# Reordering of the last two tiles across the tensor and vector engines, with the final half-row store moved to the scalar queue

A Trainium2 kernel in raw Bass, reviewed for correctness before it was run.

## The reference

~~~python
import numpy as np
import jax
import jax.numpy as jnp
def _softmax(x, axis=-1):
    return jax.nn.softmax(x, axis=axis)
def _gelu(x):
    return jax.nn.gelu(x, approximate=True)
def _silu(x):
    return jax.nn.silu(x)
def _sigmoid(x):
    return jax.nn.sigmoid(x)
def _layernorm(x, axis=-1, eps=1e-05):
    m = jnp.mean(x, axis=axis, keepdims=True)
    v = jnp.var(x, axis=axis, keepdims=True)
    return (x - m) / jnp.sqrt(v + eps)
def _scatter_add(tgt, idx, src, axis=0):
    return tgt.at[idx].add(src)
def _segment_sum(src, seg, n):
    return jax.ops.segment_sum(src, seg, n)
kernel_name = 'mk_adaln_ffn_d1_seqx_r8_29704f'
def setup_inputs(seed: int=0):
    np.random.seed(seed)
    _w = jnp.asarray
    def _rec_inputs():
        import jax
        import jax.numpy as jnp
        _rk = jax.random.key(seed)
        x = -0.000125 + 0.9999 * jax.random.normal(jax.random.fold_in(_rk, 1), (128, 32, 512), jnp.float32)
        _lenS = 32 - jax.random.randint(jax.random.fold_in(_rk, 7), (128,), 0, max(1, 32 // 4) + 1, jnp.int32)
        _lenS2 = 32 - jax.random.randint(jax.random.fold_in(_rk, 8), (128,), 0, max(1, 32 // 4) + 1, jnp.int32)
        cond_128 = 0.0061147 + 1.02565 * jax.random.normal(jax.random.fold_in(_rk, 11), (128, 128), jnp.float32)
        fside_S_0 = -0.022604 + 0.987366 * jax.random.normal(jax.random.fold_in(_rk, 12), (32,), jnp.float32)
        return (x, cond_128, fside_S_0)
    x, cond_128, fside_S_0 = _rec_inputs()
    def _L0_cond_setup():
        import jax, jax.numpy as jnp
        import numpy as np
        from jax import lax
        N, C_IN, L = (32, 32, 512)
        C_OUT, K, GROUPS = (32, 9, 4)
        C_DIM, PAD, STRIDE = (128, 4, 1)
        key = jax.random.key(seed)
        k1, k2, k3, k4, k5 = jax.random.split(key, 5)
        x = jax.random.normal(k1, (N, C_IN, L), dtype=jnp.float32)
        c = jax.random.normal(k2, (N, C_DIM), dtype=jnp.float32)
        weight = jax.random.normal(k3, (C_OUT, C_IN // GROUPS, K), dtype=jnp.float32)
        c_weight = jax.random.normal(k4, (C_OUT, C_DIM), dtype=jnp.float32)
        bias = jax.random.normal(k5, (C_OUT,), dtype=jnp.float32)
        return {'x': x, 'c': c, 'weight': weight, 'c_weight': c_weight, 'bias': bias}
    _L0_cond_all = _L0_cond_setup()
    _L0_cond_in = {k: v for k, v in _L0_cond_all.items() if k in ('weight', 'c_weight')}
    del _L0_cond_all
    def _L0_ffn_setup():
        import jax, jax.numpy as jnp
        import numpy as np
        SCALING = 32.0 / 16.0
        key = jax.random.key(seed)
        ks = jax.random.split(key, 7)
        B, T, D, O, R, E = (4, 256, 512, 512, 16, 8)
        x = jax.random.normal(ks[0], (B, T, D), dtype=jnp.float32)
        base_W = jax.random.normal(ks[1], (O, D), dtype=jnp.float32) * D ** (-0.5)
        base_b = jax.random.normal(ks[2], (O,), dtype=jnp.float32) * 0.01
        router_W = jax.random.normal(ks[3], (2 * E - 1, D), dtype=jnp.float32) * D ** (-0.5)
        router_b = jax.random.normal(ks[4], (2 * E - 1,), dtype=jnp.float32) * 0.01
        A = jax.random.normal(ks[5], (E, R, D), dtype=jnp.float32) * D ** (-0.5)
        Bm = jax.random.normal(ks[6], (E, O, R), dtype=jnp.float32) * R ** (-0.5)
        assigned_idx = 0
        others = [i for i in range(E) if i != assigned_idx]
        expert_map = jnp.array([assigned_idx] * E + others, dtype=jnp.int32)
        return {'x': x, 'base_W': base_W, 'base_b': base_b, 'router_W': router_W, 'router_b': router_b, 'A': A, 'B': Bm, 'expert_map': expert_map}
    _L0_ffn_all = _L0_ffn_setup()
    _L0_ffn_in = {k: v for k, v in _L0_ffn_all.items() if k in ('base_W', 'base_b', 'router_W', 'router_b', 'A', 'B', 'expert_map')}
    del _L0_ffn_all
    return {'x': x, 'cond_128': cond_128, 'fside_S_0': fside_S_0, 'L0_cond_weight': _L0_cond_in['weight'], 'L0_cond_c_weight': _L0_cond_in['c_weight'], 'L0_ffn_base_W': _L0_ffn_in['base_W'], 'L0_ffn_base_b': _L0_ffn_in['base_b'], 'L0_ffn_router_W': _L0_ffn_in['router_W'], 'L0_ffn_router_b': _L0_ffn_in['router_b'], 'L0_ffn_A': _L0_ffn_in['A'], 'L0_ffn_B': _L0_ffn_in['B'], 'L0_ffn_expert_map': _L0_ffn_in['expert_map']}
def reference(x, cond_128, fside_S_0, L0_cond_weight, L0_cond_c_weight, L0_ffn_base_W, L0_ffn_base_b, L0_ffn_router_W, L0_ffn_router_b, L0_ffn_A, L0_ffn_B, L0_ffn_expert_map):
    import jax
    import jax.numpy as jnp
    def _L0_cond_ref(x, c, weight, c_weight, bias):
        import jax, jax.numpy as jnp
        import numpy as np
        from jax import lax
        N, C_IN, L = (32, 32, 512)
        C_OUT, K, GROUPS = (32, 9, 4)
        C_DIM, PAD, STRIDE = (128, 4, 1)
        out = lax.conv_general_dilated(x, weight, window_strides=(STRIDE,), padding=[(PAD, PAD)], dimension_numbers=('NCH', 'OIH', 'NCH'), feature_group_count=GROUPS)
        ctx = jnp.einsum('nd,od->no', c, c_weight)
        out = out + ctx[:, :, None] + bias[None, :, None]
        return out
    def _L0_ffn_ref(x, base_W, base_b, router_W, router_b, A, B, expert_map):
        import jax, jax.numpy as jnp
        import numpy as np
        SCALING = 32.0 / 16.0
        E = A.shape[0]
        base_out = jnp.einsum('btd,od->bto', x, base_W) + base_b
        logits = jnp.einsum('btd,nd->btn', x, router_W) + router_b
        probs = jax.nn.softmax(logits, axis=-1)
        topk_p, topk_i = jax.lax.top_k(probs, E)
        mapped = expert_map[topk_i]
        onehot = (mapped[..., None] == jnp.arange(E)).astype(x.dtype)
        w = jnp.einsum('btk,btke->bte', topk_p, onehot)
        h = jnp.einsum('btd,erd->bter', x, A)
        lora = jnp.einsum('bter,eor->bto', h * w[..., None], B) * SCALING
        return base_out + lora
    x = x + _L0_ffn_ref(_L0_cond_ref(x, cond_128, L0_cond_weight, L0_cond_c_weight, fside_S_0), L0_ffn_base_W, L0_ffn_base_b, L0_ffn_router_W, L0_ffn_router_b, L0_ffn_A, L0_ffn_B, L0_ffn_expert_map)
    return x
_drawn_inputs = setup_inputs
def setup_inputs(seed=0):
    import zlib
    import numpy as np
    out = dict(_drawn_inputs(seed))
    spreads = {}
    factors = {'L0_ffn_base_b': 64.0, 'L0_ffn_router_b': 49.948}
    for name, (base, spread) in spreads.items():
        noise = np.random.default_rng([zlib.crc32(name.encode()), seed]).standard_normal(out[name].shape)
        drawn = base * np.exp(spread * noise) if base else spread * noise
        out[name] = jnp.asarray(drawn.astype(out[name].dtype))
    for name, factor in factors.items():
        out[name] = (out[name] * factor).astype(out[name].dtype)
    return out
~~~

## The kernel before

This version passed the check below.

~~~python
from contextlib import ExitStack
import concourse.bass as bass
from concourse import mybir
F32 = mybir.dt.float32
BF16 = mybir.dt.bfloat16
F32R = mybir.dt.float32r
I32 = mybir.dt.int32
ALU = mybir.AluOpType
ACT = mybir.ActivationFunctionType
AX_X = mybir.AxisListType.X
P = 128
N, C, L = 128, 32, 512
TAPS, GROUPS, PAD = 9, 4, 4
E, R = 8, 16
ROUTES = 2 * E - 1
TOP = E
LORA_SCALE = 32.0 / 16.0
LOWEST = -3.0e38
Q = P // C
TILES = N // Q
HALVES = 2
CH = C // HALVES
PAIR = 2 * Q
BP = P // CH
M = L // BP
MI = M + 1
BLOCKS = 2
MK = M // 2
TERMS = 3
START = 2
RUNS = BP // 2
HR = E * R
FRONT = HR + ROUTES + 1
WIDE = FRONT + L
BANK = 512
HALF = L // 2
XRING = 4
URING = 4
FIRST_UNIT = START * HALVES
UNROLL = 4
WARM_UP, WARM_BETWEEN, WARM_END = 9, 7, 4
def build(nc, x_start, x_even, x_odd, x_rows, conv_w, cond, wide_w, up_w, biases, expert_map, out):
    ctx = ExitStack()
    with ctx:
        def sb(name, shape, dt=F32):
            return ctx.enter_context(nc.sbuf_tensor(name, shape, dt))
        def pb(name, shape):
            return ctx.enter_context(nc.psum_tensor(name, shape, F32))
        def sem(name):
            return ctx.enter_context(nc.semaphore(name))
        conv_sb = sb("conv_sb", [P, HALVES, BLOCKS, P])
        conv_sum = sb("conv_sum", [P, HALVES, P])
        conv_hi = sb("conv_hi", [P, HALVES, BLOCKS + 1, P], F32R)
        conv_lo = sb("conv_lo", [P, HALVES, BLOCKS + 1, P], F32R)
        cond_in_sb = sb("cond_in_sb", [P, N + HALVES * P + HALVES])
        cond_t_sb = cond_in_sb[:, 0:N]
        cond_w_sb = cond_in_sb[:, N:N + HALVES * P].rearrange("p (h q) -> p h q", h=HALVES)
        conv_b_sb = cond_in_sb[:, N + HALVES * P:]
        cond_sb = sb("cond_sb", [P, HALVES, N])
        wide_sb = sb("wide_sb", [P, RUNS, WIDE])
        wide_hi = sb("wide_hi", [P, RUNS, WIDE], F32R)
        wide_lo = sb("wide_lo", [P, RUNS, WIDE], F32R)
        biases_sb = sb("biases_sb", [P, L + ROUTES])
        base_b_sb = biases_sb[:, 0:L]
        router_b_sb = biases_sb[:, L:]
        up_sb = sb("up_sb", [P, L])
        up_hi = sb("up_hi", [P, L], F32R)
        up_lo = sb("up_lo", [P, L], F32R)
        map_i = sb("map_i", [P, ROUTES], I32)
        map_f = sb("map_f", [P, ROUTES])
        is_expert = sb("is_expert", [P, E, ROUTES])
        ident = sb("ident", [P, P])
        zeros = sb("zeros", [P, L], BF16)
        zero_exp = sb("zero_exp", [P, 1])
        x_in = [sb(f"x_in{i}", [P, HALVES, PAIR, MI]) for i in range(START)]
        x_hi = [sb(f"x_hi{i}", [P, HALVES, PAIR, MI], F32R) for i in range(START)]
        x_lo = [sb(f"x_lo{i}", [P, HALVES, PAIR, MI], F32R) for i in range(START)]
        even = [sb(f"even{i}", [P, PAIR, MK + 1]) for i in range(URING)]
        terms = [sb(f"terms{i}", [P, TERMS, PAIR, MK]) for i in range(URING)]
        terms_hi = [sb(f"terms_hi{i}", [P, TERMS, PAIR, MK], F32R) for i in range(2)]
        terms_lo = [sb(f"terms_lo{i}", [P, TERMS, PAIR, MK], F32R) for i in range(2)]
        common = sb("common", [P, PAIR, MK])
        y_rows = [sb(f"y_rows{i}", [P, HALVES, PAIR, M]) for i in range(2)]
        xr = [sb(f"xr{i}", [P, L]) for i in range(XRING)]
        y = [sb(f"y{i}", [P, RUNS, P]) for i in range(2)]
        y_hi = [sb(f"y_hi{i}", [P, RUNS, P], F32R) for i in range(2)]
        y_lo = [sb(f"y_lo{i}", [P, RUNS, P], F32R) for i in range(2)]
        logits = [sb(f"logits{i}", [P, ROUTES]) for i in range(2)]
        minus_best = [sb(f"minus_best{i}", [P, 1]) for i in range(2)]
        top = [sb(f"top{i}", [P, TOP]) for i in range(2)]
        exps = [sb(f"exps{i}", [P, ROUTES]) for i in range(2)]
        total = [sb(f"total{i}", [P, 1]) for i in range(2)]
        inv = [sb(f"inv{i}", [P, 1]) for i in range(2)]
        spread = [sb(f"spread{i}", [P, E, ROUTES]) for i in range(2)]
        expert_w = [sb(f"expert_w{i}", [P, E]) for i in range(2)]
        hw = [sb(f"hw{i}", [P, E * R]) for i in range(2)]
        hw_hi = [sb(f"hw_hi{i}", [P, P], F32R) for i in range(2)]
        hw_lo = [sb(f"hw_lo{i}", [P, P], F32R) for i in range(2)]
        conv_banks = pb("conv_banks", [P, 2, BANK])
        conv_ps = conv_banks[:, :, :].rearrange("p h (n m) -> p h n m", m=M)
        own_ps = conv_banks[:, 0, :].rearrange("p (a n k) -> p a n k", a=2, k=MK)
        common_ps = conv_banks[:, 1, 0:PAIR * MK].rearrange("p (n k) -> p n k", k=MK)
        hwt_bank = pb("hwt_bank", [P, BANK])
        hwt_ps = hwt_bank[:, 0:P]
        odd_bank = pb("odd_bank", [P, BANK])
        odd_ps = odd_bank[:, 0:PAIR * MK].rearrange("p (n k) -> p n k", k=MK)
        wide_ps = [pb(f"wide_ps{i}", [P, 2, BANK]) for i in range(2)]
        first_ps = wide_ps[0][:, :, 0:Q * M].rearrange("p h (n m) -> p h n m", m=M)
        cond_ps = odd_bank[:, 0:HALVES * N].rearrange("p (h n) -> p h n", h=HALVES)
        conv_w_in = sem("conv_w_in")
        cond_in = sem("cond_in")
        wide_in = [sem(f"wide_in{i}") for i in range(RUNS // 2)]
        up_in = sem("up_in")
        biases_in = sem("biases_in")
        map_in = sem("map_in")
        zeros_ready = sem("zeros_ready")
        conv_hi_ready = sem("conv_hi_ready")
        conv_lo_ready = sem("conv_lo_ready")
        conv_summed = sem("conv_summed")
        conv_sum_hi_ready = sem("conv_sum_hi_ready")
        conv_sum_lo_ready = sem("conv_sum_lo_ready")
        x_first_in = sem("x_first_in")
        x_second_in = sem("x_second_in")
        x_third_in = sem("x_third_in")
        x_hi_first = sem("x_hi_first")
        x_hi_ready = sem("x_hi_ready")
        x_lo_first = sem("x_lo_first")
        first_done = sem("first_done")
        y_rows_first = sem("y_rows_first")
        cond_summed = sem("cond_summed")
        cond_biased = sem("cond_biased")
        wide_hi_ready = sem("wide_hi_ready")
        wide_lo_ready = sem("wide_lo_ready")
        up_hi_ready = sem("up_hi_ready")
        up_lo_ready = sem("up_lo_ready")
        map_ready = sem("map_ready")
        ident_zeroed = sem("ident_zeroed")
        ident_ready = sem("ident_ready")
        terms_loaded = [sem(f"terms_loaded{i}") for i in range(URING)]
        xr_loaded = [sem(f"xr_loaded{i}") for i in range(XRING)]
        stored = [sem(f"stored{i}") for i in range(XRING)]
        odd_ready = sem("odd_ready")
        differences_ready = sem("differences_ready")
        terms_hi_ready = sem("terms_hi_ready")
        terms_lo_ready = sem("terms_lo_ready")
        common_done = sem("common_done")
        common_ready = sem("common_ready")
        conv_done = sem("conv_done")
        y_rows_ready = sem("y_rows_ready")
        y_ready = sem("y_ready")
        y_hi_ready = sem("y_hi_ready")
        y_lo_ready = sem("y_lo_ready")
        front_done = sem("front_done")
        linear_done = sem("linear_done")
        logits_ready = sem("logits_ready")
        top_ready = sem("top_ready")
        best_ready = sem("best_ready")
        exps_ready = sem("exps_ready")
        inv_ready = sem("inv_ready")
        rest_ready = sem("rest_ready")
        weight_ready = sem("weight_ready")
        spread_ready = sem("spread_ready")
        expert_w_ready = sem("expert_w_ready")
        hw_ready = sem("hw_ready")
        hwt_done = sem("hwt_done")
        hw_hi_ready = sem("hw_hi_ready")
        hw_lo_ready = sem("hw_lo_ready")
        out_done = sem("out_done")
        xr_biased = sem("xr_biased")
        out_added = sem("out_added")
        def steps_of(eng, step):
            for t in range(UNROLL):
                step(t, t, t // 2)
            with eng.Fori(1, TILES // UNROLL - 2) as group:
                for k in range(UNROLL):
                    step(group * UNROLL + k, k, group * (UNROLL // 2) + k // 2)
            for t in range(TILES - 2 * UNROLL, TILES + 1):
                step(t, t % UNROLL, t // 2)
        def from_tile(t, least):
            return not isinstance(t, int) or t >= least
        def up_to_tile(t, most):
            return not isinstance(t, int) or t <= most
        def unit_of(k, p, ahead):
            pairs = (k % 2 + ahead) // 2
            return (k + ahead) % 2, p + pairs, (k // 2 + pairs) % 2
        def split_wide(eng, ops, runs):
            for r in runs:
                eng.wait_ge(wide_hi_ready, r + 1)
                ops.tensor_tensor(wide_lo[:, r, :], wide_sb[:, r, :],
                                  wide_hi[:, r, :].bitcast(F32), ALU.subtract)\
                    .then_inc(wide_lo_ready, 1)
        def sums_of(t, k):
            if isinstance(t, int) and t >= TILES - 2:
                return conv_banks[:, :, :] if t == TILES - 2 else wide_ps[0][:, :, :]
            return wide_ps[k % 2][:, :, :]
        def linear_sums(t, k):
            flat = sums_of(t, k).rearrange("p b n -> p (b n)")
            return flat[:, FRONT:FRONT + 2 * (BANK - FRONT)]\
                .rearrange("p (b n) -> p b n", b=2)[:, :, 0:HALF]
        def rest_of(t, k):
            return sums_of(t, k)[:, 0, FRONT + HALF:FRONT + HALF + ROUTES]
        def weight_of(t, k):
            return sums_of(t, k)[:, 0, FRONT + HALF + 2 * E:FRONT + HALF + 2 * E + ROUTES]
        block = ctx.enter_context(nc.Block())
        @block.sync
        def _(sync):
            sync.dma_start(x_in[0][:, :, 0:Q, :], x_start[0, :, :, 0:Q, :])\
                .then_inc(x_first_in, 16)
            sync.dma_start(cond_in_sb[:, :], cond).then_inc(cond_in, 16)
            sync.dma_start(x_in[0][:, :, Q:, :], x_start[0, :, :, Q:, :]).then_inc(x_second_in, 16)
            for r in range(0, RUNS, 2):
                sync.dma_start(wide_sb[:, r:r + 2, :], wide_w[:, r:r + 2, :])\
                    .then_inc(wide_in[r // 2], 16)
            sync.dma_start(x_in[1][:, :, :, :], x_start[1]).then_inc(x_third_in, 16)
            def load_terms(u, i):
                sync.dma_start(even[i][:, :, :], x_even[u]).then_inc(terms_loaded[i], 16)
                sync.dma_start(terms[i][:, TERMS - 1, :, :], x_odd[u])\
                    .then_inc(terms_loaded[i], 16)
            load_terms(0, 0)
            sync.dma_start(up_sb[:, :], up_w).then_inc(up_in, 16)
            load_terms(1, 1)
            sync.dma_start(xr[0][:, :], x_rows[0]).then_inc(xr_loaded[0], 16)
            load_terms(2, 2)
            sync.dma_start(xr[1][:, :], x_rows[1]).then_inc(xr_loaded[1], 16)
            load_terms(3, 3)
            def step(t, k, p):
                if from_tile(t, 2):
                    sync.wait_ge(out_added, t - 1)
                    sync.dma_start(out[t - 2], xr[(k - 2) % XRING][:, :])\
                        .then_inc(stored[(k - 2) % XRING], 16)
                if from_tile(t, 1) and up_to_tile(t, TILES - 2):
                    i = (k + 1) % XRING
                    if from_tile(t, 3):
                        sync.wait_ge(stored[i], (t - 3 - i) * 4 + 16)
                    sync.dma_start(xr[i][:, :], x_rows[t + 1]).then_inc(xr_loaded[i], 16)
                if up_to_tile(t, TILES - 9):
                    sync.wait_ge(terms_lo_ready, t + 1)
                    load_terms(t + 8 - FIRST_UNIT, k % URING)
            steps_of(sync, step)
            last = (TILES - 1) % XRING
            for b in range(2):
                columns = slice(b * HALF, (b + 1) * HALF)
                sync.wait_ge(out_added, TILES + b)
                sync.dma_start(out[TILES - 1, :, columns], xr[last][:, columns])\
                    .then_inc(stored[last], 16)
            for i in range(XRING):
                sync.wait_ge(stored[i], 16 * (TILES // XRING + (1 if i == last else 0)))
        @block.scalar
        def _(act):
            act.dma_start(conv_sb[:, :, :, :], conv_w).then_inc(conv_w_in, 16)
            act.wait_ge(zeros_ready, 1)
            nc.scalar.activation(zero_exp[:, :], zeros[:, 0:1], ACT.Exp)
            act.wait_ge(conv_w_in, 16)
            for h in range(HALVES):
                nc.scalar.activation(conv_hi[:, h, 0:BLOCKS, :], conv_sb[:, h, :, :], ACT.Copy)\
                    .then_inc(conv_hi_ready, 1)
            act.wait_ge(conv_summed, 1)
            nc.scalar.activation(conv_hi[:, :, BLOCKS, :], conv_sum[:, :, :], ACT.Copy)\
                .then_inc(conv_sum_hi_ready, 1)
            act.wait_ge(x_second_in, 16)
            nc.scalar.activation(x_hi[0][:, :, Q:, :], x_in[0][:, :, Q:, :], ACT.Copy)\
                .then_inc(x_hi_ready, 1)
            def wide_high(runs):
                for r in runs:
                    act.wait_ge(wide_in[r // 2], 16)
                    nc.scalar.activation(wide_hi[:, r, :], wide_sb[:, r, :], ACT.Copy)\
                        .then_inc(wide_hi_ready, 1)
            def exponentials(t, k):
                act.wait_ge(best_ready, t + 1)
                nc.scalar.activation(exps[k % 2][:, :], logits[k % 2][:, :], ACT.Exp,
                                     bias=minus_best[k % 2][:, 0:1],
                                     accum_out=total[k % 2][:, :]).then_inc(exps_ready, 1)
            def odd_up(u, i):
                act.wait_ge(terms_loaded[i], ((u - FIRST_UNIT - i) // URING + 1) * 32
                            if isinstance(u, int) else (u - FIRST_UNIT - i) * 8 + 32)
                if from_tile(u, FIRST_UNIT + 1):
                    act.wait_ge(differences_ready, u - FIRST_UNIT)
                nc.scalar.copy(odd_ps, terms[i][:, TERMS - 1, :, :]).then_inc(odd_ready, 1)
            def terms_high(u, i):
                act.wait_ge(differences_ready, u - FIRST_UNIT + 1)
                if from_tile(u, FIRST_UNIT + 2):
                    act.wait_ge(conv_done, u - 3)
                nc.scalar.activation(terms_hi[i % 2][:, :, :, :], terms[i][:, :, :, :], ACT.Copy)\
                    .then_inc(terms_hi_ready, 1)
            def y_high(t, k):
                act.wait_ge(y_ready, t + 1)
                if from_tile(t, 2):
                    act.wait_ge(linear_done, t - 1)
                nc.scalar.activation(y_hi[k % 2][:, :, :], y[k % 2][:, :, :], ACT.Copy)\
                    .then_inc(y_hi_ready, 1)
            def hw_high(t, k):
                if from_tile(t, 2):
                    act.wait_ge(out_done, t - 1)
                act.wait_ge(hwt_done, t + 1)
                nc.scalar.activation(hw_hi[k % 2][:, :], hwt_ps, ACT.Copy)\
                    .then_inc(hw_hi_ready, 1)
            wide_high(range(RUNS // 2))
            y_high(0, 0)
            wide_high(range(RUNS // 2, RUNS))
            act.wait_ge(x_third_in, 16)
            nc.scalar.activation(x_hi[1][:, :, :, :], x_in[1][:, :, :, :], ACT.Copy)\
                .then_inc(x_hi_ready, 1)
            y_high(1, 1)
            odd_up(FIRST_UNIT, 0)
            act.wait_ge(up_in, 16)
            nc.scalar.activation(up_hi[:, :], up_sb[:, :], ACT.Copy, scale=LORA_SCALE)\
                .then_inc(up_hi_ready, 1)
            terms_high(FIRST_UNIT, 0)
            odd_up(FIRST_UNIT + 1, 1)
            def step(t, k, p):
                if from_tile(t, 1) and up_to_tile(t, TILES - 2):
                    y_high(t + 1, k + 1)
                if from_tile(t, 1):
                    hw_high(t - 1, k - 1)
                if up_to_tile(t, TILES - 1):
                    exponentials(t, k)
                if up_to_tile(t, TILES - 6):
                    terms_high(t + 5, (k + 1) % URING)
                if up_to_tile(t, TILES - 7):
                    odd_up(t + 6, (k + 2) % URING)
            steps_of(act, step)
        @block.gpsimd
        def _(pool):
            nc.gpsimd.memset(zeros[:, :], 0.0).then_inc(zeros_ready, 1)
            nc.gpsimd.memset(ident[:, :], 0.0).then_inc(ident_zeroed, 1)
            pool.wait_ge(ident_zeroed, 1)
            nc.gpsimd.affine_select(out=ident[:, :], in_=ident[:, :], compare_op=ALU.not_equal,
                                    fill=1.0, base=0, pattern=[[-1, P]], channel_multiplier=1)\
                .then_inc(ident_ready, 1)
            pool.dma_start(map_i[:, :], expert_map.partition_broadcast(P)).then_inc(map_in, 16)
            pool.wait_ge(conv_w_in, 16)
            nc.gpsimd.tensor_tensor(conv_sum[:, :, :], conv_sb[:, :, 0, :], conv_sb[:, :, 1, :],
                                    ALU.add).then_inc(conv_summed, 1)
            pool.wait_ge(conv_sum_hi_ready, 1)
            nc.gpsimd.tensor_tensor(conv_lo[:, :, BLOCKS, :], conv_sum[:, :, :],
                                    conv_hi[:, :, BLOCKS, :].bitcast(F32), ALU.subtract)\
                .then_inc(conv_sum_lo_ready, 1)
            pool.dma_start(biases_sb[:, :], biases.partition_broadcast(P)).then_inc(biases_in, 16)
            def bias_rows(t, k):
                pool.wait_ge(xr_loaded[k], (t - k) * 4 + 16)
                nc.gpsimd.tensor_tensor(xr[k][:, :], xr[k][:, :], base_b_sb[:, :], ALU.add)\
                    .then_inc(xr_biased, 1)
            def terms_low(u, i):
                pool.wait_ge(terms_hi_ready, u - FIRST_UNIT + 1)
                nc.gpsimd.tensor_tensor(terms_lo[i % 2][:, :, :, :], terms[i][:, :, :, :],
                                        terms_hi[i % 2][:, :, :, :].bitcast(F32), ALU.subtract)\
                    .then_inc(terms_lo_ready, 1)
            def y_low(t, k):
                pool.wait_ge(y_hi_ready, t + 1)
                nc.gpsimd.tensor_tensor(y_lo[k % 2][:, :, :], y[k % 2][:, :, :],
                                        y_hi[k % 2][:, :, :].bitcast(F32), ALU.subtract)\
                    .then_inc(y_lo_ready, 1)
            split_wide(pool, nc.gpsimd, range(1))
            y_low(0, 0)
            pool.wait_ge(map_in, 16)
            nc.gpsimd.tensor_copy(map_f[:, :], map_i[:, :]).then_inc(map_ready, 1)
            pool.wait_ge(map_ready, 1)
            for e in range(E):
                nc.gpsimd.tensor_scalar(is_expert[:, e, :], map_f[:, :], float(e), None,
                                        ALU.is_equal).then_inc(map_ready, 1)
            y_low(1, 1)
            terms_low(FIRST_UNIT, 0)
            pool.wait_ge(biases_in, 16)
            def step(t, k, p):
                if up_to_tile(t, TILES - 1):
                    bias_rows(t, k)
                if from_tile(t, 1) and up_to_tile(t, TILES - 2):
                    y_low(t + 1, k + 1)
                if up_to_tile(t, TILES - 6):
                    terms_low(t + 5, (k + 1) % URING)
            steps_of(pool, step)
        @block.tensor
        def _(pe):
            def keep_warm(bank, count):
                for n in range(count):
                    nc.tensor.matmul(bank, zeros[:, 0:P], zeros[:, :], start=True, stop=True)
            def conv_first(sums, i, h, first, last):
                n = 0
                for w, a in ((conv_hi, x_hi), (conv_lo, x_hi), (conv_hi, x_lo)):
                    for b in range(BLOCKS):
                        mm = nc.tensor.matmul(sums, w[:, h, b, :],
                                              a[i][:, h, first:last, b:b + M], start=n == 0,
                                              stop=n == 3 * BLOCKS - 1)
                        n += 1
                return mm
            def conv_second_pair(h):
                pe.wait_ge(x_lo_first, h + 3)
                if h == 0:
                    pe.wait_ge(y_rows_first, 2 * HALVES)
                conv_first(conv_ps[:, h, :, :], 1, h, 0, PAIR).then_inc(conv_done, 1)
            def conv(t, k, p):
                i, h = k % 2, k % 2
                if not from_tile(t, 1):
                    pe.wait_ge(conv_sum_lo_ready, 1)
                pe.wait_ge(y_rows_ready, t + 2)
                pe.wait_ge(terms_lo_ready, t + 1)
                for j in (TERMS - 1, 0, 1):
                    sums = common_ps if j == TERMS - 1 else own_ps[:, j, :, :]
                    for w, a in ((conv_hi, terms_hi), (conv_lo, terms_hi), (conv_hi, terms_lo)):
                        mm = nc.tensor.matmul(sums, w[:, h, j, :], a[i][:, j, :, :],
                                              start=w is conv_hi and a is terms_hi,
                                              stop=a is terms_lo)
                    if j == TERMS - 1:
                        mm.then_inc(common_done, 1)
                mm.then_inc(conv_done, 1)
            FRONT_BANK, NEXT_BANK = 0, 1
            HIGH, W_REST, Y_REST = (y_hi, wide_hi), (y_hi, wide_lo), (y_lo, wide_hi)
            def linear(t, k, runs, banks=(FRONT_BANK, NEXT_BANK),
                       products=(HIGH, W_REST, Y_REST), last=(RUNS - 1, Y_REST)):
                for r in runs:
                    for product in products:
                        a, w = product
                        for b in banks:
                            columns = (0, FRONT + HALF) if b == FRONT_BANK else (FRONT + HALF, WIDE)
                            mm = nc.tensor.matmul(
                                sums_of(t, k)[:, b, 0:columns[1] - columns[0]], a[k % 2][:, r, :],
                                w[:, r, columns[0]:columns[1]],
                                start=r == 0 and product is HIGH,
                                stop=r == last[0] and product is last[1])
                return mm
            def turn_hw(t, k):
                if not from_tile(t, 1):
                    pe.wait_ge(ident_ready, 1)
                pe.wait_ge(hw_ready, t + 1)
                nc.tensor.transpose(hwt_ps, hw[k % 2][:, :], ident[:, :])\
                    .then_inc(hwt_done, 1)
            def up(t, k, groups=((FRONT_BANK, NEXT_BANK),)):
                if not from_tile(t, 1):
                    pe.wait_ge(up_lo_ready, 1)
                pe.wait_ge(hw_hi_ready, t + 1)
                for n, group in enumerate(groups):
                    for a, w in ((hw_hi, up_hi), (hw_hi, up_lo), (hw_lo, up_hi)):
                        if a is hw_lo and n == 0:
                            pe.wait_ge(hw_lo_ready, t + 1)
                        for b in group:
                            first = FRONT if b == FRONT_BANK else 0
                            mm = nc.tensor.matmul(
                                sums_of(t, k)[:, b, first:first + HALF], a[k % 2][:, :],
                                w[:, b * HALF:(b + 1) * HALF], start=False, stop=True,
                                skip_group_check=True)
                    mm.then_inc(out_done, 1)
            pe.wait_ge(zeros_ready, 1)
            keep_warm(wide_ps[1][:, 1, :], WARM_UP)
            for a in range(PAIR // Q):
                pe.wait_ge(x_lo_first, a + 1)
                for h in range(HALVES):
                    if a == 0:
                        pe.wait_ge(conv_lo_ready, h + 1)
                    sums = first_ps[:, h, :, :] if a == 0 else conv_ps[:, h, Q:, :]
                    mm = conv_first(sums, 0, h, a * Q, (a + 1) * Q)
                mm.then_inc(first_done, 1)
                if a == 0:
                    pe.wait_ge(cond_in, 16)
                    for h in range(HALVES):
                        mm = nc.tensor.matmul(cond_ps[:, h, :], cond_w_sb[:, h, :],
                                              cond_t_sb[:, :], start=True, stop=True)
                    mm.then_inc(cond_summed, 1)
            keep_warm(wide_ps[1][:, 1, :], WARM_BETWEEN)
            def first_step():
                runs = range(RUNS)
                pe.wait_ge(y_hi_ready, 1)
                for r in runs:
                    pe.wait_ge(wide_hi_ready, r + 1)
                    linear(0, 0, (r,), products=(HIGH,))
                pe.wait_ge(y_lo_ready, 1)
                linear(0, 0, runs, products=(Y_REST,), last=(RUNS - 1, W_REST))
                pe.wait_ge(wide_lo_ready, RUNS)
                for bank, done in ((FRONT_BANK, front_done), (NEXT_BANK, linear_done)):
                    linear(0, 0, runs, (bank,), (W_REST,), (RUNS - 1, W_REST)).then_inc(done, 1)
                conv_second_pair(0)
                conv_second_pair(1)
            def step(t, k, p):
                runs = range(RUNS)
                if isinstance(t, int) and t == TILES:
                    keep_warm(odd_bank[:, :], WARM_END)
                    turn_hw(t - 1, k - 1)
                    return up(t - 1, k - 1, ((FRONT_BANK,), (NEXT_BANK,)))
                if isinstance(t, int) and t == 0:
                    first_step()
                else:
                    pe.wait_ge(y_lo_ready, t + 1)
                    if from_tile(t, 2) and up_to_tile(t, TILES - 3):
                        pe.wait_ge(out_added, t - 1)
                    elif t == TILES - 2:
                        pe.wait_ge(y_rows_ready, TILES - 2)
                    linear(t, k, runs, (FRONT_BANK,)).then_inc(front_done, 1)
                    turn_hw(t - 1, k - 1)
                    linear(t, k, runs[:3], (NEXT_BANK,))
                    up(t - 1, k - 1)
                    linear(t, k, runs[3:], (NEXT_BANK,)).then_inc(linear_done, 1)
                if up_to_tile(t, TILES - 5):
                    conv(t, k, p)
            steps_of(pe, step)
        @block.vector
        def _(dve):
            def x_low_first(i, part):
                nc.vector.tensor_tensor(x_lo[i][part], x_in[i][part], x_hi[i][part].bitcast(F32),
                                        ALU.subtract).then_inc(x_lo_first, 1)
            def add_out(t, k):
                dve.wait_ge(xr_biased, t + 1)
                dve.wait_ge(out_done, t + 1)
                rows = xr[k][:, :].rearrange("p (b n) -> p b n", b=2)
                nc.vector.tensor_tensor(rows, linear_sums(t, k), rows, ALU.add)\
                    .then_inc(out_added, 1)
            def add_condition(rows, sums, c, ready):
                batches = c.shape[1]
                nc.vector.tensor_tensor(
                    rows.rearrange("p n (a k) -> p n k a", a=2),
                    sums.rearrange("p n (k a) -> p n k a", a=2),
                    c.unsqueeze(2).unsqueeze(3).to_broadcast([P, batches, MK, 2]), ALU.add)\
                    .then_inc(ready, 1)
            def condition(t, k, p):
                h, pair, i = unit_of(k, p, 3)
                dve.wait_ge(common_done, t)
                c = cond_sb[:, h, bass.ds(pair * PAIR, PAIR)]
                nc.vector.tensor_tensor(common[:, :, :], common_ps,
                                        c.unsqueeze(2).to_broadcast([P, PAIR, MK]), ALU.add)\
                    .then_inc(common_ready, 1)
                dve.wait_ge(conv_done, t + 2)
                dve.wait_ge(common_ready, t)
                nc.vector.tensor_tensor(
                    y_rows[i][:, h, :, :].rearrange("p n (a k) -> p a n k", a=2), own_ps,
                    common[:, :, :].unsqueeze(1).to_broadcast([P, 2, PAIR, MK]), ALU.add)\
                    .then_inc(y_rows_ready, 1)
            def difference(u, i):
                dve.wait_ge(odd_ready, u - FIRST_UNIT + 1)
                for j in range(2):
                    d = nc.vector.tensor_tensor(terms[i][:, j, :, :], even[i][:, :, j:j + MK],
                                                odd_ps, ALU.subtract)
                d.then_inc(differences_ready, 1)
            def choose(t, k):
                i = k % 2
                dve.wait_ge(front_done, t + 1)
                nc.vector.tensor_tensor(logits[i][:, :], sums_of(t, k)[:, 0, HR:HR + ROUTES],
                                        router_b_sb[:, :], ALU.add).then_inc(logits_ready, 1)
                dve.wait_ge(logits_ready, t + 1)
                nc.vector.tensor_reduce(minus_best[i][:, :], logits[i][:, :], AX_X, ALU.max,
                                        negate=True).then_inc(best_ready, 1)
                nc.vector.max(top[i][:, :], logits[i][:, :]).then_inc(top_ready, 1)
            def mark(t, k):
                i = k % 2
                if not from_tile(t, 1):
                    dve.wait_ge(top_ready, 1)
                nc.vector.match_replace(rest_of(t, k), top[i][:, :], logits[i][:, :], LOWEST)\
                    .then_inc(rest_ready, 1)
            def weigh(t, k):
                i = k % 2
                dve.wait_ge(exps_ready, t + 1)
                nc.vector.reciprocal(inv[i][:, :], total[i][:, :]).then_inc(inv_ready, 1)
                dve.wait_ge(rest_ready, t + 1)
                nc.vector.scalar_tensor_tensor(out=weight_of(t, k), in0=rest_of(t, k),
                                               scalar=LOWEST, in1=exps[i][:, :],
                                               op0=ALU.is_equal, op1=ALU.mult)\
                    .then_inc(weight_ready, 1)
                dve.wait_ge(weight_ready, t + 1)
                nc.vector.tensor_tensor(spread[i][:, :, :], is_expert[:, :, :],
                                        weight_of(t, k).unsqueeze(1).to_broadcast([P, E, ROUTES]),
                                        ALU.mult).then_inc(spread_ready, 1)
                dve.wait_ge(spread_ready, t + 1)
                nc.vector.tensor_reduce(expert_w[i][:, :], spread[i][:, :, :], AX_X, ALU.add)\
                    .then_inc(expert_w_ready, 1)
                if from_tile(t, 2):
                    dve.wait_ge(hwt_done, t - 1)
                dve.wait_ge(inv_ready, t + 1)
                dve.wait_ge(expert_w_ready, t + 1)
                nc.vector.scalar_tensor_tensor(
                    out=hw[i][:, :].rearrange("p (e r) -> p e r", e=E),
                    in0=sums_of(t, k)[:, 0, 0:HR].rearrange("p (e r) -> p e r", e=E),
                    scalar=inv[i][:, 0:1],
                    in1=expert_w[i][:, :].unsqueeze(2).to_broadcast([P, E, R]),
                    op0=ALU.mult, op1=ALU.mult).then_inc(hw_ready, 1)
            def turn(t, k):
                if isinstance(t, int) and t < 2:
                    dve.wait_ge(y_rows_first, HALVES * (t + 1))
                else:
                    dve.wait_ge(y_rows_ready, t - k % 2)
                if from_tile(t, 2):
                    dve.wait_ge(y_lo_ready, t - 1)
                own = slice(Q * (k % 2), Q * (k % 2) + Q)
                nc.vector.transpose(
                    y[k % 2][:, :, :].rearrange("p r (n h o) -> p h n r o", n=Q, h=HALVES),
                    y_rows[(k // 2) % 2][:, :, own, :]).then_inc(y_ready, 1)
            def hw_low(t, k):
                if up_to_tile(t, TILES - 2):
                    dve.wait_ge(top_ready, t + 2)
                dve.wait_ge(hw_hi_ready, t + 1)
                if from_tile(t, 2):
                    dve.wait_ge(out_done, t - 1)
                nc.vector.tensor_tensor(hw_lo[k % 2][:, :], hwt_ps,
                                        hw_hi[k % 2][:, :].bitcast(F32), ALU.subtract)\
                    .then_inc(hw_lo_ready, 1)
            every = slice(None)
            dve.wait_ge(x_first_in, 16)
            nc.vector.tensor_copy(x_hi[0][:, :, 0:Q, :], x_in[0][:, :, 0:Q, :])\
                .then_inc(x_hi_first, 1)
            dve.wait_ge(x_hi_first, 1)
            x_low_first(0, (every, every, slice(0, Q), every))
            for h in range(HALVES):
                dve.wait_ge(conv_hi_ready, h + 1)
                nc.vector.tensor_tensor(conv_lo[:, h, 0:BLOCKS, :], conv_sb[:, h, :, :],
                                        conv_hi[:, h, 0:BLOCKS, :].bitcast(F32), ALU.subtract)\
                    .then_inc(conv_lo_ready, 1)
            dve.wait_ge(x_hi_ready, 1)
            x_low_first(0, (every, every, slice(Q, PAIR), every))
            dve.wait_ge(cond_summed, 1)
            for h in range(HALVES):
                nc.vector.tensor_scalar(cond_sb[:, h, :], cond_ps[:, h, :], conv_b_sb[:, h:h + 1],
                                        None, ALU.add).then_inc(cond_biased, 1)
            dve.wait_ge(cond_biased, HALVES)
            for a, sums in ((0, first_ps), (1, conv_ps[:, :, Q:, :])):
                dve.wait_ge(first_done, a + 1)
                own = slice(a * Q, (a + 1) * Q)
                for h in range(HALVES):
                    add_condition(y_rows[0][:, h, own, :], sums[:, h, :, :], cond_sb[:, h, own],
                                  y_rows_first)
                turn(a, a)
            split_wide(dve, nc.vector, range(1, RUNS))
            dve.wait_ge(up_hi_ready, 1)
            nc.vector.scalar_tensor_tensor(out=up_lo[:, :], in0=up_sb[:, :], scalar=LORA_SCALE,
                                           in1=up_hi[:, :].bitcast(F32), op0=ALU.mult,
                                           op1=ALU.subtract).then_inc(up_lo_ready, 1)
            dve.wait_ge(x_hi_ready, 2)
            for h in range(HALVES):
                x_low_first(1, (every, h, every, every))
            difference(FIRST_UNIT, 0)
            for h in range(HALVES):
                dve.wait_ge(conv_done, h + 1)
                add_condition(y_rows[1][:, h, :, :], conv_ps[:, h, :, :],
                              cond_sb[:, h, PAIR:2 * PAIR], y_rows_ready)
            dve.wait_ge(biases_in, 16)
            def step(t, k, p):
                if from_tile(t, 1) and up_to_tile(t, TILES - 4):
                    condition(t, k, p)
                if up_to_tile(t, TILES - 3):
                    turn(t + 2, k + 2)
                if up_to_tile(t, TILES - 6):
                    difference(t + 5, (k + 1) % URING)
                if up_to_tile(t, TILES - 1):
                    choose(t, k)
                if from_tile(t, 1):
                    hw_low(t - 1, k - 1)
                if up_to_tile(t, TILES - 1):
                    if not from_tile(t, 1):
                        dve.wait_ge(map_ready, 1 + E)
                    mark(t, k)
                    weigh(t, k)
                if from_tile(t, 1) and up_to_tile(t, TILES - 1):
                    add_out(t - 1, (k - 1) % UNROLL)
            steps_of(dve, step)
            dve.wait_ge(xr_biased, TILES)
            for b in range(2):
                half = xr[(TILES - 1) % XRING][:, b * HALF:(b + 1) * HALF]
                dve.wait_ge(out_done, TILES + b)
                nc.vector.tensor_tensor(half, linear_sums(TILES - 1, 1)[:, b, :], half, ALU.add)\
                    .then_inc(out_added, 1)
def kernel(x, cond_128, fside_S_0, L0_cond_weight, L0_cond_c_weight, L0_ffn_base_W, L0_ffn_base_b,
           L0_ffn_router_W, L0_ffn_router_b, L0_ffn_A, L0_ffn_B, L0_ffn_expert_map):
    import numpy as np
    from concourse import bacc
    from concourse.bass_utils import run_bass_kernel_spmd
    x = np.asarray(x)
    per = C // GROUPS
    blocks = np.pad(x, ((0, 0), (0, 0), (PAD, BP - PAD)))
    blocks = blocks.reshape(N // PAIR, PAIR, HALVES, CH, MI, BP).transpose(0, 5, 3, 2, 1, 4)
    blocks = blocks.reshape(N // PAIR, P, HALVES, PAIR, MI)
    units = blocks[START:].transpose(0, 2, 1, 3, 4).reshape(-1, P, PAIR, MI)
    w = np.asarray(L0_cond_weight)
    conv = np.zeros((BP, CH, HALVES, BLOCKS, BP, CH), w.dtype)
    for b in range(BLOCKS):
        for s in range(BP):
            for r in range(BP):
                tap = BP * b + s - r
                if 0 <= tap < TAPS:
                    for g in range(GROUPS):
                        h, own = g * per // CH, slice(g * per % CH, g * per % CH + per)
                        conv[s, own, h, b, r, own] = w[g * per:(g + 1) * per, :, tap].T
    def by_output_row(a):
        a = np.asarray(a).reshape(HALVES, CH, -1)
        return np.stack([a] * BP).transpose(0, 2, 1, 3).reshape(P, HALVES, -1)
    def by_position(a):
        a = np.asarray(a).reshape(-1, MK, 2, BP // 2, 2)
        return a.transpose(3, 1, 2, 4, 0).reshape(P, RUNS, -1)
    columns = [by_position(L0_ffn_A), by_position(L0_ffn_router_W), by_position(L0_ffn_base_W)]
    columns[1] = np.pad(columns[1], ((0, 0), (0, 0), (0, FRONT - HR - ROUTES)))
    given = {
        "x_start": blocks[:START],
        "x_even": units[..., 0::2],
        "x_odd": units[..., 1::2],
        "x_rows": x.reshape(TILES, P, L),
        "conv_w": conv.reshape(P, HALVES, BLOCKS, P),
        "cond": np.concatenate([np.asarray(cond_128).T,
                                by_output_row(L0_cond_c_weight).transpose(2, 1, 0).reshape(P, -1),
                                by_output_row(fside_S_0).reshape(P, HALVES)], axis=1),
        "wide_w": np.concatenate(columns, axis=2),
        "up_w": np.asarray(L0_ffn_B).transpose(0, 2, 1).reshape(E * R, L),
        "biases": np.concatenate([L0_ffn_base_b, L0_ffn_router_b]),
        "expert_map": L0_ffn_expert_map,
    }
    nc = bacc.Bacc("TRN2", target_bir_lowering=False, num_devices=1)
    arrays, args = {}, []
    for name, a in given.items():
        a = np.ascontiguousarray(a)
        arrays[name] = a
        args.append(nc.dram_tensor(name, a.shape, mybir.dt.from_np(a.dtype),
                                   kind="ExternalInput").ap())
    out = nc.dram_tensor("out", (TILES, P, L), F32, kind="ExternalOutput").ap()
    build(nc, *args, out)
    r = run_bass_kernel_spmd(nc, [arrays], core_ids=[0])
    return r.results[0]["out"].reshape(N, C, L)
~~~

## The change

The end of the pipeline is shortened by giving the last two tiles their own schedule. The tensor engine computes the front bank of tile 31 early, inside tile 30's step. It then turns tile 31's weighted activations before applying tile 30's up projection, so real work replaces the warm-up matmuls at the tail. The vector engine follows by finishing tile 31's routing weights first and postponing tile 30's low-part split and the pending output additions. The two halves of the last output tile leave on two different DMA queues.

~~~diff
--- before.py
+++ after.py
@@ -37,9 +37,9 @@
 XRING = 4
 URING = 4
 FIRST_UNIT = START * HALVES
 UNROLL = 4
-WARM_UP, WARM_BETWEEN, WARM_END = 9, 7, 4
+WARM_UP, WARM_BETWEEN = 9, 7
 def build(nc, x_start, x_even, x_odd, x_rows, conv_w, cond, wide_w, up_w, biases, expert_map, out):
     ctx = ExitStack()
     with ctx:
         def sb(name, shape, dt=F32):
@@ -237,13 +237,11 @@
                     sync.wait_ge(terms_lo_ready, t + 1)
                     load_terms(t + 8 - FIRST_UNIT, k % URING)
             steps_of(sync, step)
             last = (TILES - 1) % XRING
-            for b in range(2):
-                columns = slice(b * HALF, (b + 1) * HALF)
-                sync.wait_ge(out_added, TILES + b)
-                sync.dma_start(out[TILES - 1, :, columns], xr[last][:, columns])\
-                    .then_inc(stored[last], 16)
+            sync.wait_ge(out_added, TILES)
+            sync.dma_start(out[TILES - 1, :, 0:HALF], xr[last][:, 0:HALF])\
+                .then_inc(stored[last], 16)
             for i in range(XRING):
                 sync.wait_ge(stored[i], 16 * (TILES // XRING + (1 if i == last else 0)))
         @block.scalar
         def _(act):
@@ -318,8 +316,11 @@
                     terms_high(t + 5, (k + 1) % URING)
                 if up_to_tile(t, TILES - 7):
                     odd_up(t + 6, (k + 2) % URING)
             steps_of(act, step)
+            last = (TILES - 1) % XRING
+            act.wait_ge(out_added, TILES + 1)
+            act.dma_start(out[TILES - 1, :, HALF:], xr[last][:, HALF:]).then_inc(stored[last], 16)
         @block.gpsimd
         def _(pool):
             nc.gpsimd.memset(zeros[:, :], 0.0).then_inc(zeros_ready, 1)
             nc.gpsimd.memset(ident[:, :], 0.0).then_inc(ident_zeroed, 1)
@@ -468,22 +469,37 @@
                 for bank, done in ((FRONT_BANK, front_done), (NEXT_BANK, linear_done)):
                     linear(0, 0, runs, (bank,), (W_REST,), (RUNS - 1, W_REST)).then_inc(done, 1)
                 conv_second_pair(0)
                 conv_second_pair(1)
+            def last_steps(t, k):
+                if t == TILES - 2:
+                    pe.wait_ge(y_lo_ready, t + 1)
+                    pe.wait_ge(y_rows_ready, TILES - 2)
+                    linear(t, k, range(RUNS), (FRONT_BANK,)).then_inc(front_done, 1)
+                    turn_hw(t - 1, k - 1)
+                    linear(t, k, range(2), (NEXT_BANK,))
+                    pe.wait_ge(y_lo_ready, t + 2)
+                    pe.wait_ge(out_added, t - 1)
+                    linear(t + 1, k + 1, range(RUNS), (FRONT_BANK,)).then_inc(front_done, 1)
+                    up(t - 1, k - 1)
+                    linear(t, k, range(2, RUNS), (NEXT_BANK,)).then_inc(linear_done, 1)
+                elif t == TILES - 1:
+                    turn_hw(t - 1, k - 1)
+                    linear(t, k, range(RUNS), (NEXT_BANK,)).then_inc(linear_done, 1)
+                    turn_hw(t, k)
+                    up(t - 1, k - 1)
+                else:
+                    up(t - 1, k - 1, ((FRONT_BANK,), (NEXT_BANK,)))
             def step(t, k, p):
                 runs = range(RUNS)
-                if isinstance(t, int) and t == TILES:
-                    keep_warm(odd_bank[:, :], WARM_END)
-                    turn_hw(t - 1, k - 1)
-                    return up(t - 1, k - 1, ((FRONT_BANK,), (NEXT_BANK,)))
+                if isinstance(t, int) and t >= TILES - 2:
+                    return last_steps(t, k)
                 if isinstance(t, int) and t == 0:
                     first_step()
                 else:
                     pe.wait_ge(y_lo_ready, t + 1)
-                    if from_tile(t, 2) and up_to_tile(t, TILES - 3):
+                    if from_tile(t, 2):
                         pe.wait_ge(out_added, t - 1)
-                    elif t == TILES - 2:
-                        pe.wait_ge(y_rows_ready, TILES - 2)
                     linear(t, k, runs, (FRONT_BANK,)).then_inc(front_done, 1)
                     turn_hw(t - 1, k - 1)
                     linear(t, k, runs[:3], (NEXT_BANK,))
                     up(t - 1, k - 1)
@@ -636,18 +652,26 @@
                 if up_to_tile(t, TILES - 6):
                     difference(t + 5, (k + 1) % URING)
                 if up_to_tile(t, TILES - 1):
                     choose(t, k)
+                if isinstance(t, int) and t == TILES - 1:
+                    add_out(t - 2, (k - 2) % UNROLL)
+                    dve.wait_ge(top_ready, t + 1)
+                    mark(t, k)
+                    weigh(t, k)
+                    hw_low(t - 1, k - 1)
+                    return
                 if from_tile(t, 1):
                     hw_low(t - 1, k - 1)
                 if up_to_tile(t, TILES - 1):
                     if not from_tile(t, 1):
                         dve.wait_ge(map_ready, 1 + E)
                     mark(t, k)
                     weigh(t, k)
-                if from_tile(t, 1) and up_to_tile(t, TILES - 1):
+                if from_tile(t, 1) and up_to_tile(t, TILES - 3):
                     add_out(t - 1, (k - 1) % UNROLL)
             steps_of(dve, step)
+            add_out(TILES - 2, (TILES - 2) % UNROLL)
             dve.wait_ge(xr_biased, TILES)
             for b in range(2):
                 half = xr[(TILES - 1) % XRING][:, b * HALF:(b + 1) * HALF]
                 dve.wait_ge(out_done, TILES + b)
~~~

## The check

The check is the build for the chip, then a run in the instruction-level simulator with its race detector on. The run must end, and the outputs must be finite and agree with the reference within bounds. The ways it can end:

A. it passes
B. a data race: two accesses to the same memory (SBUF, PSUM or DRAM) that nothing orders, a PSUM bank conflict among them
C. a semaphore race: a wait that different increments can meet, or an increment or clear that is not ordered with a wait and can change what the wait sees
D. deadlock or hang: instructions wait on each other for ever, whether the build finds the cycle, the simulator stops, or the run times out
E. NaN or inf turns up in an output or on the way
F. wrong values: finite, but they differ from the reference by more than the check allows
G. a read of memory that was never written or still holds another tile's data, or an access out of bounds
H. the build refuses the kernel: no space, an operand or instruction that the hardware rules do not allow, or a check of the builder such as low-precision accumulation
I. the chip stops the program with an error

## The review, before the run

TILES is 32, so the changed trips are t = 30, 31, 32, all unrolled with integer t.

**hwt_ps (one bank, one buffer; least trusted).** Every `turn_hw` writes `hwt_ps = hwt_bank[:, 0:P]`. ACT reads it in `hw_high` and DVE reads it in `hw_low`.
- In ordinary trips DVE runs `hw_low(t - 1)` and then `weigh(t)`. `hw_ready >= t + 1` therefore implies that the previous tile's transpose has been read. That program order is the only guard, because `turn_hw` waits on nothing but `hw_ready`.
- The new t = 31 branch runs `mark(t, k)`, `weigh(t, k)`, then `hw_low(t - 1, k - 1)`. `weigh(31)` raises `hw_ready` to 32 while `hw_low(30)` has not yet read `hwt_ps`.
- PE at t = 31 runs `turn_hw(30)`, the NEXT bank of `linear(31)`, `turn_hw(31)`, then `up(30)`. `turn_hw(31)` needs only `hw_ready >= 32` before it overwrites `hwt_ps`.
- The wait that would order it, `hw_lo_ready >= 31`, sits inside `up(30)`, one call later.
- The transpose write on PE and the `tensor_tensor` read on DVE are thus unordered on the same bytes and bank. The Trainium skill's PSUM page says that such concurrent access by two engines to one bank and quadrant is a collision, not an arbitrated stall.
- If PE wins, `hw_lo[0]` becomes tile 31's transpose minus tile 30's high part, which corrupts output tile 30.
- `hw_high(31)` on ACT, released by `hwt_done >= 32`, is also unordered with the late `hw_low(30)`.
- `linear(31)`'s 12 matmuls may delay PE in practice, but they are not an ordering.
- ACT's `hw_high(30)` is safe: it precedes `exponentials(31)` on ACT, and `weigh(31)` waits for `exps_ready >= 32`.

**Wide banks.** Tile 29 uses `wide_ps[1]`, tile 30 `conv_banks`, tile 31 `wide_ps[0]`.
- Early `linear(31)` FRONT waits `out_added >= 29`, so `add_out(28)` has drained `wide_ps[0]`. Safe.
- `conv_banks` is free after `y_rows_ready >= 30` (2 preamble increments plus 28 `condition` trips). Safe.
- While DVE works in bank 0 of `conv_banks` or `wide_ps[0]`, PE writes other banks; `up` into bank 0 follows `hw_ready`. Safe.
- Start flags: splitting tile 30's NEXT runs into 0–1 and 2–3 keeps one start per bank, and the matmuls in between go elsewhere. Safe.

**Deadlock.**
- `front_done` 32 needs `hw_ready >= 30`, `y_lo_ready >= 32` and `out_added >= 29`. The last comes from DVE t = 29.
- `y_high(31)` needs `linear_done >= 30`, from PE t = 29.
- `add_out(29)` needs `out_done >= 30`, supplied by `up(29)` after `hw_low(29)` at DVE t = 30.
- `up(30)` gets `hw_lo_ready` 31 without depending on later PE work. No cycle.

**Counts.**
- `front_done` and `linear_done` each reach 32.
- `out_done` reaches 33, with the last `up` adding two.
- `out_added`: `add_out(0..28)`, 29 and 30 give 31, then two halves give 33. SP waits 32 and ACT waits 33.
- `stored[3]`: seven whole tiles plus two halves give 144, exactly the final wait. Two queues may add in either order because only the total is awaited. The earlier wait of 112 precedes both increments.

**Other buffers.**
- `hw[1]`: `weigh(31)` waits `hwt_done >= 30`. Safe.
- `y_hi[1]` and `y_lo[1]` for tile 31 follow `linear_done >= 30`. Safe.
- `hw_hi` and `hw_lo` reuse waits on `out_done` 29 and 30. Safe.
- `xr`: the two halves are disjoint, and each store follows its own addition.
- `logits[1]` and `exps[1]`: `weigh(29)` already waited for `exps_ready >= 30`.

Shapes, dtypes and arithmetic are unchanged. No new operand form appears, and no unwritten memory is read.

The one unclosed suspicion is `hwt_ps`, and a race detector should report it whatever the timing.

Chances: A 4%, B 89%, C 2%, D 1%, E 0.5%, F 2%, G 0.5%, H 0.5%, I 0.5%.

Forecast: B.

## The result

The version failed with a data race.

~~~text
PsumBankConflict: PSUM bank conflict (core 0): PE WRITE(hwt_bank) and the earlier DVE READ(hwt_bank) both use PSUM bank 2, partitions 0-31, and nothing orders them: the earlier instruction is DVE instruction #512 and engine PE is only synchronized with DVE instructions through #511. Two engines may not access one 2048-byte PSUM bank within the same 32-partition quadrant at the same time, reads included and whether or not their bytes overlap (here partitions 0-127 on DVE and 0-127 on PE): the bank is one single-ported RAM per partition and the hardware does not arbitrate. On trn2 the NEFF runs to completion and NRT reports TRAINIUM_NC_ERROR_TYPE_PSUM_COLLISION (NRT_EXEC_COMPLETED_WITH_ERR, code 1004), a colliding read can return corrupted data and a colliding Activation or DVE write is mostly dropped; measured for every pairing of a PE write, an Activation read or write and a DVE read or write in one block, clean across quadrants and across banks. Order the two with a semaphore wait, or put them on different banks. (neuron-cc's scheduler fences such pairs, in a pass concourse does not run; Tile serializes the accesses to each PSUM bank.)
Prior Instruction I-2065 : DVE TensorTensor wait:S[out_done]>=29 out=[dt.float32r@hw_lo0_set:[[128, 128], [1, 128]]] in=[dt.float32@hwt_bank_set:[[512, 128], [1, 128]], dt.float32@hw_hi0_set:[[128, 128], [1, 128]]] op=AluOpType.subtract  update:S[hw_lo_ready]++1
Current Instruction I-1423 :  PE Matmult wait:S[hw_ready]>=32 out=[dt.float32@hwt_bank_set:[[512, 128], [1, 128]]] in=[dt.float32@ident_set:[[128, 128], [1, 128]], dt.float32@hw1_set:[[128, 128], [1, 128]]] start_tensor_calc=True stop_tensor_calc=True is_transpose=True tile_size=(128, 128) tile_position=(0, 0)  update:S[hwt_done]++1
~~~

## The repair

A later version passed the same check. Against the failing version:

~~~diff
--- before.py
+++ after.py
@@ -193,6 +193,8 @@
             if isinstance(t, int) and t >= TILES - 2:
                 return conv_banks[:, :, :] if t == TILES - 2 else wide_ps[0][:, :, :]
             return wide_ps[k % 2][:, :, :]
+        def hwt_of(t):
+            return odd_bank[:, 0:P] if isinstance(t, int) and t == TILES - 1 else hwt_ps
         def linear_sums(t, k):
             flat = sums_of(t, k).rearrange("p b n -> p (b n)")
             return flat[:, FRONT:FRONT + 2 * (BANK - FRONT)]\
@@ -290,7 +292,7 @@
                 if from_tile(t, 2):
                     act.wait_ge(out_done, t - 1)
                 act.wait_ge(hwt_done, t + 1)
-                nc.scalar.activation(hw_hi[k % 2][:, :], hwt_ps, ACT.Copy)\
+                nc.scalar.activation(hw_hi[k % 2][:, :], hwt_of(t), ACT.Copy)\
                     .then_inc(hw_hi_ready, 1)
             wide_high(range(RUNS // 2))
             y_high(0, 0)
@@ -308,6 +310,10 @@
             def step(t, k, p):
                 if from_tile(t, 1) and up_to_tile(t, TILES - 2):
                     y_high(t + 1, k + 1)
+                if isinstance(t, int) and t == TILES - 1:
+                    exponentials(t, k)
+                    hw_high(t - 1, k - 1)
+                    return
                 if from_tile(t, 1):
                     hw_high(t - 1, k - 1)
                 if up_to_tile(t, TILES - 1):
@@ -423,7 +429,7 @@
                 if not from_tile(t, 1):
                     pe.wait_ge(ident_ready, 1)
                 pe.wait_ge(hw_ready, t + 1)
-                nc.tensor.transpose(hwt_ps, hw[k % 2][:, :], ident[:, :])\
+                nc.tensor.transpose(hwt_of(t), hw[k % 2][:, :], ident[:, :])\
                     .then_inc(hwt_done, 1)
             def up(t, k, groups=((FRONT_BANK, NEXT_BANK),)):
                 if not from_tile(t, 1):
@@ -602,7 +608,7 @@
                 dve.wait_ge(hw_hi_ready, t + 1)
                 if from_tile(t, 2):
                     dve.wait_ge(out_done, t - 1)
-                nc.vector.tensor_tensor(hw_lo[k % 2][:, :], hwt_ps,
+                nc.vector.tensor_tensor(hw_lo[k % 2][:, :], hwt_of(t),
                                         hw_hi[k % 2][:, :].bitcast(F32), ALU.subtract)\
                     .then_inc(hw_lo_ready, 1)
             every = slice(None)
~~~

## Which parts matter

Each of these was run through the same check:

- only the part of the repair at lines 196 to 196 (from `def linear_sums(t, k):`) of the failing version: failed with a data race, as before
- only the part of the repair at lines 311 to 311 (from `if from_tile(t, 1):`) of the failing version: failed with a data race ("PsumBankConflict: PSUM bank conflict (core 0): PE WRITE(hwt_bank) and the earlier Activation READ(hwt_bank) both use PSUM bank 2, partitions 0-31, and nothing orders them: the earlier instruction is Activation instruction #163 and engine PE is only synchronized with Activation instructions through #162. Two engines may not access one 2048-byte PSUM bank within the same 32-partition quadrant at the same time, reads included and whether or not their bytes overlap (here partitions 0-127 on Activation and 0-127 on PE): the bank is one single-ported RAM per p")
- the repair without its part at lines 293 to 293 (from `nc.scalar.activation(hw_hi[k % 2][:, :], hwt_ps, ACT.Copy)\`) of the failing version: failed with a data race ("PsumBankConflict: PSUM bank conflict (core 0): Activation READ(hwt_bank) and the earlier DVE READ(hwt_bank) both use PSUM bank 2, partitions 0-31, and nothing orders them: the earlier instruction is DVE instruction #512 and engine Activation is only synchronized with DVE instructions through #511. Two engines may not access one 2048-byte PSUM bank within the same 32-partition quadrant at the same time, reads included and whether or not their bytes overlap (here partitions 0-127 on DVE and 0-127 on Activation): the bank is one single-ported RAM per partit")
- the repair without its part at lines 311 to 311 (from `if from_tile(t, 1):`) of the failing version: passed the check
- the repair without its part at lines 426 to 426 (from `nc.tensor.transpose(hwt_ps, hw[k % 2][:, :], ident[:, :])\`) of the failing version: failed with a data race ("PsumBankConflict: PSUM bank conflict (core 0): PE WRITE(hwt_bank) and the earlier Activation READ(hwt_bank) both use PSUM bank 2, partitions 0-31, and nothing orders them: the earlier instruction is Activation instruction #163 and engine PE is only synchronized with Activation instructions through #162. Two engines may not access one 2048-byte PSUM bank within the same 32-partition quadrant at the same time, reads included and whether or not their bytes overlap (here partitions 0-127 on Activation and 0-127 on PE): the bank is one single-ported RAM per p")
- the repair without its part at lines 605 to 605 (from `nc.vector.tensor_tensor(hw_lo[k % 2][:, :], hwt_ps,`) of the failing version: gave wrong values ("output 0 (128, 32, 512): relative error 2.162e-01 (under 2e-2 is asked for); farthest at (126, 3, 404): 128.07791137695312 for -121.33740997314453")

## Why

The fault is that tile 31's transpose overwrites `hwt_ps` with nothing making it wait for DVE's read of tile 30's transpose.

`hwt_ps` is a single buffer, `hwt_bank[:, 0:P]`. `turn_hw` writes it on PE, `hw_high` reads it on ACT, and `hw_low` reads it on DVE.

Before the change, two orderings protected DVE's read. On DVE, `hw_low(t - 1, k - 1)` ran before `weigh(t, k)`, so `hw_ready` at t + 1 implied that the read was over. On PE, `up(t - 1, k - 1)` contains `pe.wait_ge(hw_lo_ready, t + 1)` for its own tile, and it came before the next tile's `turn_hw`.

The change removed both for tile 31:

- The new DVE branch for `t == TILES - 1` runs `mark(t, k)`, `weigh(t, k)`, then `hw_low(t - 1, k - 1)`. `weigh(31)` raises `hw_ready` to 32 one instruction before `hw_low(30)`.
- The new PE branch runs `turn_hw(t, k)` and then `up(t - 1, k - 1)`. The wait for `hw_lo_ready` of 31 now follows the transpose that needs it.

The tool's message matches. The prior instruction waits `out_done>=29` and writes `hw_lo0`, which is `hw_low(30)`: t - 1 = 29 and 30 % 2 = 0. The current one waits `hw_ready>=32` and reads `hw1`, which is `turn_hw(31)`. DVE instruction #512 is `hw_low(30)`. PE is synchronized only through #511, the end of `weigh(31)`.

A second pair is also open. `hw_high(31)` on ACT is released by `hwt_done` at 32, which does not follow `hw_low(30)` either. The repair without its part at line 293 reports this pair: an Activation read of `hwt_bank` against DVE #512.

The repair adds `hwt_of`, which places tile 31's transpose in `odd_bank[:, 0:P]`, and uses it in `turn_hw`, `hw_high` and `hw_low`. Tile 31 then shares neither bytes nor a bank with tile 30, so this is a cure and does not merely silence the check. `odd_bank` is free by then: its last DVE reader is `difference(31)` at t = 26, earlier in DVE's order than `weigh(31)`. ACT and DVE reading the new place are ordered by `hw_hi_ready`.

The runs separate the parts:

- The helper alone (line 196) changes nothing, since nothing calls it.
- Without line 426, PE still writes `hwt_bank` and a race remains.
- Without line 293, ACT reads `hwt_bank` instead of `odd_bank`, and races with DVE.
- Without line 605 there is no race report, but the values are wrong. `hw_low(31)` subtracts from tile 30's transpose. The farthest element has batch index 126, and tile 31 holds batches 124 to 127.
- Without line 311 the repair passes, so moving `exponentials(31)` ahead of `hw_high(30)` is no part of the cure. Alone it opens another race: `exps_ready` at 32 no longer implies that `hw_high(30)` has finished, and the tool then names Activation #163.

So the needed parts are the helper and its three uses.

Restoring either old ordering should also work: `hw_low(30)` before `weigh(31)`, or `turn_hw(31)` after `up(30)`. Both are not run. The evidence does not settle what the values would have been in the failing version, because the check stopped at the race.

## On a chip

It can do harm on a chip. The Trainium skill's page "PSUM — Partial Sum Buffer" says that a PE write and a VectorE read of one bank and quadrant at the same time raise a collision error and return wrong data; by the code, a transpose that lands first would also spoil `hw_lo` for tile 30. Whether the two overlap in time on a chip is not run.

## The review in hindsight

The review chose B and named the pair the tool reported. The deciding step was following `hw_ready` back to its increment: "`weigh(31)` raises `hw_ready` to 32 while `hw_low(30)` has not yet read `hwt_ps`", then noting that the `hw_lo_ready` wait sits inside `up(30)`, "one call later". Its side remark on `hw_high(31)` against `hw_low(30)` was confirmed by the run without line 293. Its clearance of `hw_high(30)` held too: the run with only line 311 undoes that order, and the tool then names the ACT read.

One statement was wrong. "That program order is the only guard, because `turn_hw` waits on nothing but `hw_ready`" overlooks PE's own program order. In ordinary trips `up(t - 1)`, with its wait on `hw_lo_ready`, runs before the next tile's `turn_hw`, so there were at least two guards. The PE half of the change, putting `turn_hw(t, k)` ahead of `up(t - 1, k - 1)`, was as necessary to the fault as the DVE half.

## What to carry to other kernels

When calls are reordered at the end of a pipeline, list every reader of each single-buffered PSUM bank and find what makes the next writer wait for each one. A semaphore proves nothing of what its engine does after the increment, so moving a read behind that increment, or a write ahead of the wait that covered the read, can remove an ordering no line states. If the overlap is to stay, give the later tile another bank, check that the earlier users of that bank are ordered before the new write, and change the writer and all readers together: here each missed use gave a race or wrong values.
